# A change to a kernel

A Trainium2 kernel in Tile. Each change is traced through the code before it is run; then its result is given, and at the end why.

## The inputs

The reference program's inputs, by name, type and shape:

~~~text
x: float32 [32, 64, 128]
ctx_1024: float32 [32, 1601, 128]
mask_BxS2_bk0: bool [32, 1601]
L0_xattn_ln_x_g: float32 [128]
L0_xattn_ln_x_b: float32 [128]
L0_xattn_ln_l_g: float32 [128]
L0_xattn_ln_l_b: float32 [128]
L0_xattn_Wq: float32 [128, 1024]
L0_xattn_Wkv: float32 [128, 2048]
L0_xattn_Wout: float32 [1024, 128]
L0_xattn_ln_o_g: float32 [128]
L0_xattn_ln_o_b: float32 [128]
L0_attn_Wq: float32 [128, 128]
L0_attn_bq: float32 [128]
L0_attn_Wk: float32 [128, 128]
L0_attn_bk: float32 [128]
L0_attn_Wv: float32 [128, 128]
L0_attn_bv: float32 [128]
L0_attn_Wo: float32 [128, 128]
L0_attn_bo: float32 [128]
L0_attn_slopes: float32 [16]
L0_ffn_clip_x: float32 [1]
L0_ffn_clip_down: float32 [1]
L0_ffn_w_gate: float32 [352, 128]
L0_ffn_w_up: float32 [352, 128]
L0_ffn_w_down: float32 [128, 352]
~~~

## The kernel

This version passes the check below.

~~~python
from contextlib import ExitStack
from dataclasses import replace
import concourse.bass as bass
import concourse.tile as tile
from concourse import bass_isa, mybir
from concourse._compat import with_exitstack
FP = mybir.dt.float32
U8 = mybir.dt.uint8
I32 = mybir.dt.int32
AF = mybir.ActivationFunctionType
ALU = mybir.AluOpType
AX = mybir.AxisListType
PSUM = bass.MemoryType.PSUM
P = 128
D = 128
B = 32
SL = 64
NP = B // 2
S2 = 1601
SW = 448
CAPS = [448] * 9 + [320] * 8 + [192] * 7 + [64] * 8
H = 16
E = 64
HD = D // H
FI = 352
EPS = 1e-5
BIG = 1e30
MAGIC = 12582912.0
QMAX = 127.0
@with_exitstack
def perceiver_layer(
    ctx: ExitStack,
    tc: tile.TileContext,
    x, context, mask,
    ln_x_g, ln_x_b, ln_l_g, ln_l_b, wq, wkv, wout, ln_o_g, ln_o_b,
    swq, sbq, swk, sbk, swv, sbv, swo, sbo, slopes,
    clip_x, clip_down, w_gate, w_up, w_down,
    out,
):
    nc = tc.nc
    const = ctx.enter_context(tc.tile_pool(name="const", bufs=1))
    prep = ctx.enter_context(tc.tile_pool(name="prep", bufs=1, side="right"))
    early = ExitStack()
    look = early.enter_context(tc.tile_pool(name="look", bufs=1, side="right"))
    small = ctx.enter_context(tc.tile_pool(name="small", bufs=4))
    ps_s = ctx.enter_context(tc.tile_pool(name="ps_s", bufs=3, space=PSUM))
    ps_t = ctx.enter_context(tc.tile_pool(name="ps_t", bufs=2, space=PSUM))
    ps_m = ctx.enter_context(tc.tile_pool(name="ps_m", bufs=3, space=PSUM))
    def bank_t():
        return ps_t.tile([P, 512], FP, tag="t", name="bank_t")
    def bank_m():
        return ps_m.tile([P, 512], FP, tag="m", name="bank_m")
    def bank_s():
        return ps_s.tile([P, 512], FP, tag="s", name="bank_s")
    def piece(eng, shape, src, name, pool=prep, dtype=FP):
        r = pool.tile(shape, dtype, name=name, tag=name)
        eng.dma_start(out=r, in_=src)
        return r
    heads = wkv.rearrange("d (k c f) -> d k c f", k=2, f=P)
    mk = piece(nc.sync, [B, S2], mask, "mk", look, dtype=U8)
    wq_sb = piece(nc.sync, [P, 8, P], wq.rearrange("d (c f) -> d c f", f=P), "wq_sb", look)
    wk_sb = piece(nc.sync, [P, 8, P], heads[:, 0], "wk_sb", look)
    def row(ap, n=D, name=None):
        return piece(nc.scalar, [P, n], ap.partition_broadcast(P), name, const)
    gl_r, bl_r = row(ln_l_g, name="gl_r"), row(ln_l_b, name="bl_r")
    gx_r, bx_r = row(ln_x_g, name="gx_r"), row(ln_x_b, name="bx_r")
    sw_sb = prep.tile([P, 4, D], FP, name="sw_sb")
    for j, w in enumerate((swq, swk, swv, swo)):
        nc.scalar.dma_start(out=sw_sb[:, j, :], in_=w)
    wv_sb = piece(nc.scalar, [P, 8, P], heads[:, 1], "wv_sb")
    wout_sb = piece(nc.scalar, [P, 8, D], wout.rearrange("(c f) d -> f c d", f=P), "wout_sb")
    sbq_c = piece(nc.scalar, [P, 1], sbq.unsqueeze(1), "sbq_c", const)
    sbk_c = piece(nc.scalar, [P, 1], sbk.unsqueeze(1), "sbk_c", const)
    slo_r = row(slopes, H, name="slo_r")
    sbv_r, sbo_r = row(sbv, name="sbv_r"), row(sbo, name="sbo_r")
    go_r, bo_r = row(ln_o_g, name="go_r"), row(ln_o_b, name="bo_r")
    ones = const.tile([P, P], FP, name="ones")
    nc.vector.memset(ones, 1.0)
    free = const.tile([P, P], FP, name="free")
    nc.vector.tensor_tensor_scan(free, ones, ones, 0.0, ALU.mult, ALU.add)
    square = const.tile([P, 32], FP, name="square")
    nc.vector.transpose(square, free[:, :32])
    own_p = square[:, :1]
    for g in range(1, 4):
        nc.vector.tensor_scalar_add(
            own_p[32 * g : 32 * g + 32], own_p[32 * g : 32 * g + 32], 32.0 * g
        )
    ident = const.tile([P, P], FP, name="ident")
    nc.vector.tensor_scalar(ident, free, own_p, None, ALU.is_equal)
    mhalf = const.tile([P, NP], FP, name="mhalf")
    nc.gpsimd.memset(mhalf, -0.5)
    order = const.tile([1, B], I32, name="order")
    arm = const.tile([1, 1], I32, name="arm")
    most = look.tile([1, B], FP, name="most")
    for cap in sorted(set(CAPS), reverse=True):
        lo = CAPS.index(cap)
        nc.gpsimd.memset(most[:, lo : lo + CAPS.count(cap)], cap * B + B - 0.5)
    back = look.tile([B, S2], FP, name="back")
    units = ones[:B, :1].to_broadcast([B, S2])
    nc.vector.tensor_tensor_scan(back, units, units, float(S2 + 1), ALU.mult, ALU.subtract)
    need = look.tile([B, 1], FP, name="need")
    nc.vector.tensor_tensor_reduce(
        out=back, in0=mk, in1=back, scale=1.0, scalar=0.0,
        op0=ALU.mult, op1=ALU.max, accum_out=need,
    )
    key = look.tile([B, 1], FP, name="key")
    nc.vector.tensor_scalar(key, need, float(B), own_p[:B], ALU.mult, ALU.add)
    bt = bank_t()
    nc.tensor.transpose(bt[:1, :B], key, ident[:B, :B])
    left = look.tile([1, B], FP, name="left")
    nc.vector.tensor_scalar_add(left, bt[:1, :B], -1.0)
    rank = look.tile([1, B], FP, name="rank")
    for r in range(0, B, 8):
        nc.vector.max(out=rank[:, r : r + 8], in_=left)
        if r + 8 < B:
            nc.vector.match_replace(
                out=left, in_to_replace=rank[:, r : r + 8], in_values=left, imm_value=-1.0
            )
    nc.vector.tensor_copy(order, rank)
    nc.vector.tensor_single_scalar(order, order, B - 1, op=ALU.bitwise_and)
    over = look.tile([1, B], FP, name="over")
    nc.vector.tensor_tensor(over, rank, most, ALU.is_gt)
    far = look.tile([1, 1], FP, name="far")
    nc.vector.tensor_reduce(far, over, AX.X, ALU.max)
    nc.vector.tensor_tensor(arm, far, over[:, :1], ALU.add)
    def batch(t, u, engine=mybir.EngineType.SP):
        r = t if u == 0 else B - 1 - t
        return nc.values_load(
            order[:, r : r + 1], engines=[engine], min_val=0, max_val=B - 1,
            skip_runtime_bounds_check_because="five bits of an integer",
        )
    x1 = const.tile([P, NP, D], FP, name="x1")
    def per_tile(st, n):
        return st.unsqueeze(2).to_broadcast([P, n, D])
    def per_col(r, n):
        return r.unsqueeze(1).to_broadcast([P, n, D])
    def normalise(dst, src, n, sq, eng):
        mean = small.tile([P, n], FP, tag=f"mean{n}", name="mean")
        nc.vector.tensor_reduce(mean, src, AX.X, ALU.add)
        nc.vector.tensor_scalar_mul(mean, mean, 1.0 / D)
        eng.tensor_tensor(dst, src, per_tile(mean, n), ALU.subtract)
        nc.scalar.activation(sq, dst, AF.Square)
        rstd = small.tile([P, n], FP, tag=f"rstd{n}", name="rstd")
        nc.vector.tensor_reduce(rstd, sq, AX.X, ALU.add)
        nc.vector.tensor_scalar(rstd, rstd, 1.0 / D, EPS, ALU.mult, ALU.add)
        nc.gpsimd.tensor_tensor(rstd, rstd, mhalf[:, :n], ALU.pow)
        eng.tensor_tensor(dst, dst, per_tile(rstd, n), ALU.mult)
    def affine(dst, n, g, b, eng):
        eng.tensor_tensor(dst, dst, per_col(g, n), ALU.mult)
        eng.tensor_tensor(dst, dst, per_col(b, n), ALU.add)
    turn = [0]
    def evacuate(dst, src):
        turn[0] ^= 1
        if turn[0]:
            nc.scalar.copy(dst, src)
        else:
            nc.vector.tensor_copy(dst, src)
    def transposed(dst, srcs, copy=None):
        n = len(srcs)
        w = srcs[0].shape[0]
        bt = bank_t().rearrange("p (j c) -> p j c", c=P)
        for j, s in enumerate(srcs):
            nc.tensor.transpose(bt[:, j, :w], s, ident[:w, :w])
        (copy or evacuate)(dst, bt[:, :n, :w])
    a_sb = const.tile([P, H, D], FP, name="a_sb")
    b_sb = const.tile([P, H, D], FP, name="b_sb")
    swT = const.tile([P, 4, D], FP, name="swT")
    wqT = look.tile([P, 8, D], FP, name="wqT")
    wkT = look.tile([P, 8, D], FP, name="wkT")
    wvT = prep.tile([P, 8, D], FP, name="wvT")
    def turn_weight(dst, src, c, copy=None):
        transposed(dst[:, c : c + 4, :], [src[:, c + j, :] for j in range(4)], copy)
    def head_products(dst, left, right, scale, g):
        for par in range(2):
            pm = bank_m().rearrange("p (j c) -> p j c", c=D)
            rows = slice(E * par, E * par + E)
            for j in range(4):
                nc.tensor.matmul(
                    pm[:, j, :],
                    lhsT=left[rows, 4 * g + j, :],
                    rhs=right[rows, 4 * g + j, :],
                    start=True,
                    stop=True,
                )
            view = dst.rearrange("p (g j r) c -> p g r j c", g=2, r=2)[:, g, par]
            nc.scalar.mul(view, pm, scale)
    for g in range(2):
        turn_weight(wqT, wq_sb, 4 * g, nc.scalar.copy)
        turn_weight(wkT, wk_sb, 4 * g, nc.vector.tensor_copy)
        head_products(a_sb, wqT, wkT, E ** -0.5, g)
    blk8 = const.tile([P, H // 2], FP, name="blk8")
    sbkx = const.tile([P, H // 2], FP, name="sbkx")
    bias = const.tile([P, H, SL], FP, name="bias")
    def late_constants(k):
        if k == 0:
            for c in (0, 4):
                turn_weight(wvT, wv_sb, c)
        elif k < 3:
            head_products(b_sb, wvT, wout_sb, 1.0, k - 1)
        else:
            turn_weight(swT, sw_sb, 0)
            blk = small.tile([P, H], FP, tag="blk", name="blk")
            nc.vector.tensor_reduce(
                blk, ident.rearrange("p (h d) -> p h d", d=HD), AX.X, ALU.add
            )
            nc.vector.tensor_tensor(blk8, blk[:, : H // 2], blk[:, H // 2 :], ALU.add)
            nc.vector.tensor_scalar(sbkx, blk8, sbk_c, None, ALU.mult)
            dist = small.tile([P, SL], FP, tag="dist", name="dist", bufs=1)
            for r in range(2):
                half = slice(r * SL, (r + 1) * SL)
                nc.vector.tensor_scalar(
                    dist[half], free[half, :SL], own_p[half], float(r * SL),
                    ALU.subtract, ALU.add,
                )
            nc.vector.tensor_tensor(
                bias,
                dist.unsqueeze(1).to_broadcast([P, H, SL]),
                slo_r.unsqueeze(2).to_broadcast([P, H, SL]),
                ALU.mult,
            )
    widths = [min(P, FI - c * P) for c in range((FI + P - 1) // P)]
    NC = len(widths)
    guT = const.tile([P, 2, FI], FP, name="guT")
    dnT = const.tile([P, NC, D], FP, name="dnT")
    x3 = const.tile([P, NP, D], FP, name="x3")
    tops = const.tile([P, NP], FP, name="tops")
    magic = const.tile([P, 1], FP, name="magic")
    nc.gpsimd.memset(magic, -MAGIC)
    clips = []
    for k, clip in enumerate((clip_x, clip_down)):
        c = piece(nc.scalar, [P, 1], clip.partition_broadcast(P), f"clip{k}", const)
        clips.append(c)
    def clip_scales():
        for c in clips:
            nc.scalar.activation(c, c, AF.Exp, scale=-1.0)
            nc.vector.tensor_scalar(c, c, QMAX, QMAX, ALU.mult, ALU.add)
            nc.vector.reciprocal(c, c)
    def ffn_weight(pool, k, c):
        if k < 2:
            w, n = widths[c], D
            src = (w_gate, w_up)[k][c * P : c * P + w, :]
        else:
            w, n = P, FI
            src = w_down
        nat = pool.tile([P, FI], FP, tag="nat", name=f"nat{k}{c}", bufs=1)
        nc.sync.dma_start(out=nat[:w, :n], in_=src)
        nat = nat[:w, :n]
        s = small.tile([P, 1], FP, tag="ws", name="ws")
        nc.vector.tensor_reduce(s[:w], nat, AX.X, ALU.max, apply_absolute_value=True)
        nc.vector.tensor_scalar_mul(s[:w], s[:w], 1.0 / QMAX)
        rs = small.tile([P, 1], FP, tag="wrs", name="wrs")
        nc.vector.reciprocal(rs[:w], s[:w])
        nc.gpsimd.tensor_scalar(nat, nat, rs[:w], QMAX, ALU.mult, ALU.min)
        nc.gpsimd.tensor_scalar(nat, nat, -QMAX - 1.0, MAGIC, ALU.max, ALU.add)
        nc.gpsimd.tensor_scalar(nat, nat, MAGIC, s[:w], ALU.subtract, ALU.mult)
        if k < 2:
            transposed(guT[:, k, c * P : c * P + w].unsqueeze(1), [nat])
        else:
            for j, wj in enumerate(widths):
                bt = bank_t()
                nc.tensor.transpose(bt[:wj, :D], nat[:, j * P : j * P + wj], ident)
                evacuate(dnT[:wj, j, :], bt[:wj, :D])
    def attention(actx, name, caps):
        keep = actx.enter_context(tc.tile_pool(name=f"keep{name}", bufs=1))
        two = actx.enter_context(tc.tile_pool(name=f"two{name}", bufs=2))
        narrow = max(caps) <= SW
        def cap(t, u):
            return caps[t if u == 0 else B - 1 - t]
        def shape(t, u):
            nt, rest = divmod(cap(t, u) - SL, P)
            return nt, rest, [P] * (1 + nt) + [rest] * (rest > 0), SL + cap(t, u)
        n_max = [max(len(shape(t, u)[2]) for t in range(NP)) for u in range(2)]
        k_max = [max(shape(t, u)[3] for t in range(NP)) for u in range(2)]
        NX, NA = (3, 2) if narrow else (1, 1)
        xns = [
            [keep.tile([P, n_max[u], D], FP, name=f"xn{u}_{i}", tag=f"xn{u}_{i}") for i in range(NX)]
            for u in range(2)
        ]
        addends = [
            [keep.tile([P, k_max[u]], FP, name=f"ad{u}_{i}", tag=f"ad{u}_{i}") for i in range(NA)]
            for u in range(2)
        ]
        vxs = [
            keep.tile([P, H // 2, 2, 2, HD + 1], FP, name=f"vx{i}", tag=f"vx{i}") for i in range(2)
        ]
        lat = [slice(u * SL, (u + 1) * SL) for u in range(2)]
        tok = [lat[1], lat[0]]
        for u in range(2):
            for x_ in xns[u]:
                nc.gpsimd.memset(x_[lat[u], 0, :], 0.0)
                if not narrow:
                    nc.gpsimd.memset(x_[:, n_max[u] - 1, :], 0.0)
            for a_ in addends[u]:
                nc.gpsimd.memset(a_[:, lat[u]], 0.0)
        def clear_values():
            for i in range(2):
                nc.gpsimd.memset(vxs[i], 0.0)
                for r in range(2):
                    nc.gpsimd.memset(vxs[i][r * SL : (r + 1) * SL, :, :, r, HD:], 1.0)
        masks, lns, lnTs, xTs, qTs, oTs, probs, pTs = {}, {}, {}, {}, {}, {}, {}, {}
        def load_x(t, u):
            nc.sync.dma_start(
                out=x1[lat[u], t, :],
                in_=x[bass.ds(batch(t, u), 1)].rearrange("b i d -> (b i) d"),
            )
        def load(t, u):
            r = xns[u][t % NX]
            nt, rest, _, _ = shape(t, u)
            first = S2 - cap(t, u)
            b = batch(t, u)
            rows = context[bass.ds(b, 1)].rearrange("b s d -> (b s) d")
            nc.sync.dma_start(out=r[tok[u], 0, :], in_=rows[first : first + SL])
            lo = first + SL
            if nt:
                nc.sync.dma_start(
                    out=r[:, 1 : 1 + nt, :],
                    in_=rows[lo : lo + nt * P].rearrange("(p n) d -> p n d", n=nt),
                )
            if rest:
                nc.sync.dma_start(out=r[:rest, 1 + nt, :], in_=rows[S2 - rest :])
            m = two.tile([P, cap(t, u)], U8, tag=f"mask{u}", name=f"mask{t}_{u}")
            nc.sync.dma_start(
                out=m,
                in_=mask[bass.ds(b, 1)].rearrange("b s -> (b s)")[first:].partition_broadcast(P),
            )
            masks[t, u] = m
        def rstd_of(mv, n, twice=False):
            rstd = small.tile([P, n], FP, tag=f"rstd{n}{name}", name="rstd")
            nc.vector.tensor_scalar(
                rstd, mv[:, :, 1], 1.0 + EPS if twice else 1.0, EPS * EPS if twice else EPS,
                ALU.mult, ALU.add,
            )
            nc.gpsimd.tensor_tensor(rstd, rstd, mhalf[:, :n], ALU.pow)
            return rstd
        def latents(t):
            n = two.tile([P, D], FP, tag="ln", name=f"ln{t}")
            norm1(n, x1[:, t, :], twice=True)
            nc.vector.tensor_tensor(n, n, gl_r, ALU.mult)
            nc.vector.tensor_tensor(n, n, bl_r, ALU.add)
            lns[t] = n
        def latents_T(t):
            lnT = two.tile([P, P], FP, tag="lnT", name=f"lnT{t}")
            transposed(lnT.unsqueeze(1), [lns[t]], nc.scalar.copy)
            lnTs[t] = lnT
        def prepare(t, u):
            nt, rest, tiles, sk = shape(t, u)
            n_all = len(tiles)
            xn = xns[u][t % NX][:, :n_all]
            st = small.tile([P, n_max[u], 6], FP, tag=f"st{name}{u}", name="st")
            mv = small.tile([P, n_max[u], 2], FP, tag=f"mv{name}{u}", name="mv")
            for n in range(n_all):
                nc.vector.bn_stats(out=st[:, n, :], in_=xn[:, n, :])
                nc.vector.bn_aggr(out=mv[:, n, :], in_=st[:, n, :])
            rstd = rstd_of(mv[:, :n_all], n_all)
            shift = small.tile([P, n_max[u]], FP, tag=f"shift{name}{u}", name="shift")
            nc.vector.scalar_tensor_tensor(
                shift[:, :n_all], mv[:, :n_all, 0], -1.0, rstd, ALU.mult, ALU.mult
            )
            for n in range(n_all):
                nc.scalar.activation(
                    xn[:, n, :], xn[:, n, :], AF.Identity,
                    bias=shift[:, n : n + 1], scale=rstd[:, n : n + 1],
                )
            affine(xn, n_all, gx_r, bx_r, nc.vector)
            nc.gpsimd.tensor_copy(xn[lat[u], 0, :], lns[t][lat[u]])
            m, ad = masks.pop((t, u)), addends[u][t % NA]
            lo, hi = SL, SL + nt * P
            nc.gpsimd.tensor_scalar(
                ad[:, tok[u]], m[:, :SL], BIG, -BIG, ALU.mult, ALU.add
            )
            if nt:
                nc.gpsimd.tensor_scalar(
                    ad[:, P : P + nt * P].rearrange("q (n p) -> q n p", p=P),
                    m[:, lo:hi].rearrange("q (p n) -> q n p", n=nt),
                    BIG, -BIG, ALU.mult, ALU.add,
                )
            if rest:
                nc.gpsimd.tensor_scalar(
                    ad[:, P + nt * P : sk], m[:, hi:], BIG, -BIG, ALU.mult, ALU.add
                )
        def keys_T(t, u):
            nt, rest, _, sk = shape(t, u)
            xn = xns[u][t % NX]
            xT = two.tile(
                [P, k_max[u]], FP, tag=f"xT{u}", name=f"xT{t}_{u}", bufs=2 if narrow else 1
            )
            view = xT[:, : (1 + nt) * P].rearrange("p (n c) -> p n c", c=P)
            for n in range(0, 1 + nt, 4):
                e = min(n + 4, 1 + nt)
                transposed(view[:, n:e, :], [xn[:, j, :] for j in range(n, e)], nc.scalar.copy)
            if rest:
                transposed(xT[:, (1 + nt) * P :].unsqueeze(1), [xn[:rest, 1 + nt, :]])
            xTs[t, u] = xT
        def queries(t, h4):
            if h4 == 0:
                qTs[t] = two.tile([P, 2, H, SL], FP, tag="qT", name=f"qT{t}")
            pm = bank_m()
            for j in range(4):
                nc.tensor.matmul(
                    pm[:, j * P : (j + 1) * P], lhsT=a_sb[:, h4 + j, :], rhs=lnTs[t],
                    start=True, stop=True,
                )
            nc.scalar.copy(
                qTs[t][:, :, h4 : h4 + 4, :].rearrange("p u h i -> p h u i"),
                pm.rearrange("p (h u i) -> p h u i", h=4, u=2),
            )
        def logits(t, c, us):
            den = small.tile([P, len(us)], FP, tag=f"den{name}", name="den")
            for i, u in enumerate(us):
                sk = shape(t, u)[3]
                w = qTs[t][:, u, 2 * c : 2 * c + 2, :].rearrange("p h i -> p (h i)")
                s = two.tile(
                    [P, k_max[u]], FP, tag=f"s{u}" if narrow else "s", name=f"s{t}_{u}_{c}",
                    bufs=4 if narrow else 2,
                )[:, :sk]
                pieces = [(k, min(k + 512, sk)) for k in range(0, sk, 512)]
                low = small.tile([P, len(pieces)], FP, tag=f"low{name}{u}", name="low")
                for j, (k, e) in enumerate(pieces):
                    ps = bank_s()
                    nc.tensor.matmul(
                        ps[:, : e - k], lhsT=w, rhs=xTs[t, u][:, k:e], start=True, stop=True
                    )
                    nc.vector.tensor_tensor_reduce(
                        out=s[:, k:e], in0=ps[:, : e - k], in1=addends[u][t % NA][:, k:e],
                        scale=-1.0, scalar=3e38 if j == 0 else low[:, j - 1 : j],
                        op0=ALU.add, op1=ALU.min, accum_out=low[:, j : j + 1],
                    )
                nc.scalar.activation(
                    s, s, AF.Exp, bias=low[:, len(pieces) - 1 :], scale=-1.0,
                    accum_out=den[:, i : i + 1],
                )
                probs[t, u, c] = s
            rden = small.tile([P, len(us)], FP, tag=f"rden{name}", name="rden")
            nc.vector.reciprocal(rden, den)
            for i, u in enumerate(us):
                s = probs[t, u, c]
                nc.vector.tensor_scalar_mul(s, s, rden[:, i : i + 1])
        def turned(t, c, u):
            nt, rest, tiles, _ = shape(t, u)
            n_all = len(tiles)
            odd = c % 2
            if not odd:
                pTs[t, u, c] = two.tile(
                    [P, n_max[u], 2, P], FP, tag=f"pT{u}" if narrow else "pT",
                    name=f"pT{t}_{u}_{c}", bufs=2 if narrow else 1,
                )
            pT = pTs[t, u, c - odd]
            if 2 * n_all <= 4:
                if odd:
                    bt = bank_t()[:, : 2 * n_all * P].rearrange("p (n o c) -> p n o c", o=2, c=P)
                    for o in range(2):
                        s = probs.pop((t, u, c - 1 + o))
                        for n in range(n_all):
                            nc.tensor.transpose(
                                bt[:, n, o, :], s[:, n * P : (n + 1) * P], ident
                            )
                    nc.scalar.copy(pT[:, :n_all], bt)
                return
            s = probs.pop((t, u, c))
            for n in range(0, 1 + nt, 4):
                e = min(n + 4, 1 + nt)
                bt = bank_t().rearrange("p (j c) -> p j c", c=P)
                for j in range(n, e):
                    nc.tensor.transpose(bt[:, j - n, :], s[:, j * P : (j + 1) * P], ident)
                nc.scalar.copy(pT[:, n:e, odd, :], bt[:, : e - n, :])
            if rest:
                bt = bank_t()
                nc.tensor.transpose(bt[:rest, :P], s[:, (1 + nt) * P :], ident)
                evacuate(pT[:rest, 1 + nt, odd, :], bt[:rest, :P])
        def attend(t, c, u):
            if t not in oTs:
                oTs[t] = two.tile(
                    [P, H, 2, SL], FP, tag="oT", name=f"oT{t}", bufs=2 if narrow else 1
                )
            pT = pTs.pop((t, u, c))
            po = bank_m()
            xn = xns[u][t % NX]
            tiles = shape(t, u)[2]
            for n, k in enumerate(tiles):
                nc.tensor.matmul(
                    po[:, : 2 * P], lhsT=xn[:k, n, :],
                    rhs=pT[:k, n].rearrange("p o c -> p (o c)"),
                    start=(n == 0), stop=(n == len(tiles) - 1),
                )
            nc.vector.tensor_copy(
                oTs[t][:, 2 * c : 2 * c + 4, u, :],
                po[:, : 2 * P].rearrange("p (h i) -> p h i", i=SL),
            )
        def norm1(dst, src, twice=False):
            st = small.tile([P, 1, 6], FP, tag="st1", name="st1")
            nc.vector.bn_stats(out=st[:, 0, :], in_=src)
            mv = small.tile([P, 1, 2], FP, tag="mv1", name="mv1")
            nc.vector.bn_aggr(out=mv[:, 0, :], in_=st[:, 0, :])
            rstd = rstd_of(mv, 1, twice)
            nc.vector.tensor_scalar(dst, src, mv[:, 0, 0:1], rstd, ALU.subtract, ALU.mult)
        own = {}
        def project(t, part, parts=2):
            if part == 0:
                own[t] = bank_m()
            pm, oT = own[t], oTs[t]
            for h in range(H // parts * part, H // parts * (part + 1)):
                nc.tensor.matmul(
                    pm[:, :D], lhsT=oT[:, h].rearrange("p u i -> p (u i)"), rhs=b_sb[:, h, :],
                    start=(h == 0), stop=(h == H - 1),
                )
            if part < parts - 1:
                return
            oTs.pop(t)
            o = two.tile([P, D], FP, tag="o", name=f"o{t}")
            norm1(o, pm[:, :D])
            nc.vector.tensor_tensor(o, o, go_r, ALU.mult)
            nc.vector.tensor_tensor(o, o, bo_r, ALU.add)
            nc.vector.tensor_tensor(x1[:, t, :], x1[:, t, :], o, ALU.add)
            xl = two.tile([P, D], FP, tag="xl", name=f"xl{t}")
            norm1(xl, x1[:, t, :])
            own[t] = xl
        def self_T(t):
            xlT = two.tile([P, 2, 2, SL], FP, tag="xlT", name=f"xlT{t}")
            bt = bank_t()
            nc.tensor.transpose(bt[:, :P], own[t], ident)
            nc.scalar.copy(
                xlT,
                bt[:, :P].rearrange("p (u i) -> p u i", u=2).unsqueeze(2)
                .to_broadcast([P, 2, 2, SL]),
            )
            own[t] = xlT
        def self_qkv(t):
            xlT = own[t]
            pm = bank_m()
            nc.tensor.matmul(pm[:, :P], lhsT=swT[:, 0, :], rhs=xlT[:, :, 0, :], start=True, stop=True)
            nc.tensor.matmul(pm[:, P : 2 * P], lhsT=swT[:, 1, :], rhs=xlT[:, :, 0, :], start=True, stop=True)
            pv = pm[:, 2 * P :]
            for u in range(2):
                nc.tensor.matmul(
                    pv[:, u * D : (u + 1) * D],
                    lhsT=xlT[:, u].rearrange("p r i -> p (r i)"),
                    rhs=swT[:, 2, :], start=True, stop=True,
                )
            q = two.tile([P, P], FP, tag="q", name=f"q{t}")
            nc.vector.tensor_scalar(q, pm[:, :P], sbq_c, HD ** -0.5, ALU.add, ALU.mult)
            kx = two.tile([P, 2, H // 2, SL], FP, tag="kx", name=f"kx{t}")
            for h in range(H // 2):
                nc.scalar.activation(
                    kx[:, :, h, :], pm[:, P : 2 * P].rearrange("p (u k) -> p u k", u=2),
                    AF.Identity, bias=sbkx[:, h : h + 1], scale=blk8[:, h : h + 1],
                )
            for r in range(2):
                half = slice(r * SL, (r + 1) * SL)
                nc.vector.tensor_tensor(
                    vxs[t % 2][half, :, :, r, :HD],
                    pv[half].rearrange("p (u j r d) -> p r j u d", u=2, r=2, d=HD)[:, r],
                    sbv_r[half].rearrange("p (j r d) -> p r j d", r=2, d=HD)[:, r]
                    .unsqueeze(2).to_broadcast([SL, H // 2, 2, HD]),
                    ALU.add,
                )
            own[t] = q, kx
        def self_softmax(t):
            q, kx = own[t]
            ps = [bank_s(), bank_s()]
            for g in range(2):
                half = slice(g * SL, (g + 1) * SL)
                for u in range(2):
                    nc.tensor.matmul(
                        ps[g][u * SL : (u + 1) * SL, :],
                        lhsT=q[half, u * SL : (u + 1) * SL],
                        rhs=kx[half, u].rearrange("p h k -> p (h k)"),
                        start=True, stop=True,
                    )
            p = two.tile([P, H, SL], FP, tag="p", name=f"p{t}", bufs=1)
            stat = small.tile([P, H], FP, tag="stat", name="stat")
            for g in range(2):
                hs = slice(g * 8, g * 8 + 8)
                nc.vector.tensor_tensor(
                    p[:, hs], ps[g].rearrange("p (h k) -> p h k", k=SL), bias[:, hs], ALU.add
                )
                nc.vector.tensor_reduce(stat[:, hs], p[:, hs], AX.X, ALU.max)
                nc.vector.tensor_tensor(
                    p[:, hs], p[:, hs],
                    stat[:, hs].unsqueeze(2).to_broadcast([P, 8, SL]), ALU.subtract,
                )
                nc.scalar.activation(p[:, hs], p[:, hs], AF.Exp)
            own[t] = p
        def self_pT(t):
            pf = own[t].rearrange("p h k -> p (h k)")
            pT = two.tile([P, H // 2, P], FP, tag="spT", name=f"spT{t}", bufs=1)
            for j in range(0, H // 2, 4):
                transposed(
                    pT[:, j : j + 4, :],
                    [pf[:, (j + i) * P : (j + i + 1) * P] for i in range(4)],
                    nc.scalar.copy,
                )
            own[t] = pT
        def self_values(t):
            pT = own[t]
            W = 4 * (HD + 1)
            pc = bank_m()
            for j in range(H // 2):
                nc.tensor.matmul(
                    pc[:, j * W : (j + 1) * W],
                    lhsT=pT[:, j, :], rhs=vxs[t % 2][:, j].rearrange("p u r d -> p (u r d)"),
                    start=True, stop=True,
                )
            cx = two.tile([P, D], FP, tag="cx", name=f"cx{t}")
            rs = small.tile([P, H // 2, 2], FP, tag="rs", name="rs")
            for u in range(2):
                half = slice(u * SL, (u + 1) * SL)
                mine = pc[half, : H // 2 * W].rearrange(
                    "p (j u r d) -> p u j r d", u=2, r=2, d=HD + 1
                )[:, u]
                nc.vector.reciprocal(rs[half], mine[:, :, :, HD])
                nc.vector.tensor_tensor(
                    cx[half].rearrange("p (j r d) -> p j r d", r=2, d=HD),
                    mine[:, :, :, :HD],
                    rs[half].unsqueeze(3).to_broadcast([SL, H // 2, 2, HD]),
                    ALU.mult,
                )
            own[t] = cx
        def self_cT(t):
            cT = two.tile([P, P], FP, tag="cT", name=f"cT{t}")
            transposed(cT.unsqueeze(1), [own[t]], nc.scalar.copy)
            own[t] = cT
        def self_out(t):
            po = bank_m()
            nc.tensor.matmul(po[:, :D], lhsT=own.pop(t), rhs=swT[:, 3, :], start=True, stop=True)
            o = two.tile([P, D], FP, tag="so", name=f"so{t}")
            nc.vector.tensor_tensor(o, po[:, :D], sbo_r, ALU.add)
            nc.vector.tensor_tensor(x1[:, t, :], x1[:, t, :], o, ALU.add)
            norm1(x3[:, t, :], x1[:, t, :])
            nc.vector.tensor_reduce(
                tops[:, t : t + 1], x3[:, t, :], AX.X, ALU.max, apply_absolute_value=True
            )
        if narrow:
            steps = [(t, c, (0, 1)) for t in range(NP) for c in range(H // 2)]
        else:
            steps = [(t, c, (u,)) for t in range(NP) for u in range(2) for c in range(H // 2)]
        CH = len(steps) // NP
        later = {}
        def at(step, f, *args):
            later.setdefault(step, []).append((f, args))
        for i, (t, c, us) in enumerate(steps):
            for u in us:
                at(i + 2, turned, t, c, u)
                if c % 2:
                    at(i + 3 + (u if narrow else 0), attend, t, c - 1, u)
        for t in range(NP):
            s0, e = CH * t, CH * (t + 1)
            chain = (4, 5, 7, 8, 10, 13, 14, 15, 16) if narrow else (4, 5, 9, 10, 12, 16, 17, 18, 19)
            if narrow and t == NP - 1:
                for i in range(4):
                    at(s0 + 5 + 2 * i, project, t, i, 4)
            else:
                at(e + chain[0], project, t, 0)
                at(e + chain[1], project, t, 1)
            for k, f in zip(
                chain[2:],
                (self_T, self_qkv, self_softmax, self_pT, self_values, self_cT, self_out),
            ):
                at(e + k, f, t)
            if t + 1 < NP:
                wait = 0 if narrow else 6
                at(s0 + wait, latents, t + 1)
                at(s0 + wait + 2, latents_T, t + 1)
                for i in range(4):
                    at(e - 6 + i if not narrow else e - 5 + i, queries, t + 1, 4 * i)
            if narrow:
                for u in range(2):
                    if t + 1 < NP:
                        at(s0 + 1 + 2 * u, prepare, t + 1, u)
                        at(s0 + 5 + u, keys_T, t + 1, u)
                    if t + 2 < NP:
                        at(s0 + 5, load_x, t + 2, u)
                        at(s0 + 5, load, t + 2, u)
            else:
                for u in range(2):
                    if t + 1 < NP:
                        at(s0 + 2, load_x, t + 1, u)
                    if (t, u) != (NP - 1, 1):
                        nxt = (t + u, 1 - u)
                        at(s0 + 8 * u + 3, load, *nxt)
                        at(s0 + 8 * u + 5, prepare, *nxt)
                        at(s0 + 8 * u + 6, keys_T, *nxt)
        for k in range(4):
            at(1 + k, late_constants, k)
        at(1, clear_values)
        at(CH + 1, clip_scales)
        for i, kc in enumerate([(k, c) for k in range(2) for c in range(NC)] + [(2, 0)]):
            at(CH + 2 + 2 * i, ffn_weight, two, *kc)
        start = [(0, 0), (0, 1)] if narrow else [(0, 0)]
        for u in range(2):
            load_x(0, u)
        for t, u in start:
            load(t, u)
        if narrow:
            for u in range(2):
                load_x(1, u)
                load(1, u)
        latents(0)
        latents_T(0)
        for i in range(4):
            queries(0, 4 * i)
        for t, u in start:
            prepare(t, u)
            keys_T(t, u)
        for i in range(max(later) + 1):
            if i < len(steps):
                logits(*steps[i])
            for f, args in later.get(i, ()):
                f(*args)
    early.close()
    which = nc.values_load(
        arm, min_val=0, max_val=2, skip_runtime_bounds_check_because="a sum of two booleans"
    )
    for k in tc.Switch(which, 3):
        with ExitStack() as actx:
            attention(actx, "abc"[k], (CAPS, [SW] * B, [S2] * B)[k])
    with ExitStack() as fctx:
        ff = fctx.enter_context(tc.tile_pool(name="ff", bufs=1))
        fw = fctx.enter_context(tc.tile_pool(name="fw", bufs=2))
        def act_scale(top, cl, name):
            mx = ff.tile([P, 1], FP, name=f"mx_{name}", tag=f"mx_{name}")
            nc.vector.tensor_reduce(mx, top, AX.X, ALU.max)
            s = ff.tile([P, 1], FP, name=f"s_{name}", tag=f"s_{name}")
            nc.gpsimd.partition_all_reduce(s, mx, P, bass_isa.ReduceOp.max)
            nc.vector.tensor_tensor(s, s, cl, ALU.mult)
            rs = ff.tile([P, 1], FP, name=f"rs_{name}", tag=f"rs_{name}")
            nc.vector.reciprocal(rs, s)
            return s, rs
        def rounded(dst, src, rs):
            nc.vector.tensor_scalar(dst, src, rs, QMAX, ALU.mult, ALU.min)
            nc.vector.tensor_scalar(dst, dst, -QMAX - 1.0, MAGIC, ALU.max, ALU.add)
        s_x, rs_x = act_scale(tops, clips[0], "x")
        TB = 512
        NB = NP * P // TB
        hT = [
            ff.tile([P, NC, TB], FP, name=f"hT{i}", tag=f"hT{i}") for i in range(NB)
        ]
        mxs = ff.tile([P, NB * NC], FP, name="mxs")
        nc.gpsimd.memset(mxs, 0.0)
        for i in range(NB):
            xi = x3[:, 4 * i : 4 * i + 4, :]
            rounded(xi, xi, rs_x)
            xqT = fw.tile([P, 4, P], FP, tag="xqT", name="xqT")
            transposed(
                xqT, [xi[:, j, :] for j in range(4)],
                lambda dst, src: nc.scalar.activation(dst, src, AF.Identity, bias=magic),
            )
            rhs = xqT.rearrange("p t c -> p (t c)")
            for c, w in enumerate(widths):
                ps = [bank_s(), bank_s()]
                for k in range(2):
                    nc.tensor.matmul(
                        ps[k][:w, :], lhsT=guT[:, k, c * P : c * P + w], rhs=rhs,
                        start=True, stop=True,
                    )
                h = hT[i][:w, c, :]
                sg = fw.tile([P, TB], FP, tag="sg", name="sg")
                nc.scalar.activation(sg[:w], ps[0][:w, :], AF.Silu, scale=s_x[:w])
                nc.vector.scalar_tensor_tensor(
                    h, ps[1][:w, :], s_x[:w], sg[:w], ALU.mult, ALU.mult
                )
                nc.vector.tensor_reduce(
                    mxs[:w, i * NC + c : i * NC + c + 1], h, AX.X, ALU.max,
                    apply_absolute_value=True,
                )
        s_h, rs_h = act_scale(mxs, clips[1], "h")
        for i in range(NB):
            for c, w in enumerate(widths):
                h = hT[i][:w, c, :]
                rounded(h, h, rs_h[:w])
                nc.scalar.activation(h, h, AF.Identity, bias=magic[:w])
            for j in range(4):
                t = 4 * i + j
                pm = bank_m()
                for c, w in enumerate(widths):
                    nc.tensor.matmul(
                        pm[:, :D], lhsT=hT[i][:w, c, j * P : (j + 1) * P], rhs=dnT[:w, c, :],
                        start=(c == 0), stop=(c == NC - 1),
                    )
                y = fw.tile([P, D], FP, tag="y", name="y", bufs=8)
                nc.vector.scalar_tensor_tensor(
                    y, pm[:, :D], s_h, x1[:, t, :], ALU.mult, ALU.add
                )
                for u, q in enumerate((nc.sync, nc.scalar)):
                    engine = (mybir.EngineType.SP, mybir.EngineType.Activation)[u]
                    dst = out[bass.ds(batch(t, u, engine), 1)].rearrange("b i d -> (b i) d")
                    dst = replace(dst, dep_tracking_offset=(2 * t + u) * SL * D)
                    q.dma_start(out=dst, in_=y[u * SL : (u + 1) * SL, :])
_INS = [
    "x", "ctx_1024", "mask_BxS2_bk0",
    "L0_xattn_ln_x_g", "L0_xattn_ln_x_b", "L0_xattn_ln_l_g", "L0_xattn_ln_l_b",
    "L0_xattn_Wq", "L0_xattn_Wkv", "L0_xattn_Wout", "L0_xattn_ln_o_g", "L0_xattn_ln_o_b",
    "L0_attn_Wq", "L0_attn_bq", "L0_attn_Wk", "L0_attn_bk", "L0_attn_Wv", "L0_attn_bv",
    "L0_attn_Wo", "L0_attn_bo", "L0_attn_slopes",
    "L0_ffn_clip_x", "L0_ffn_clip_down", "L0_ffn_w_gate", "L0_ffn_w_up", "L0_ffn_w_down",
]
_OUTS = [((B, SL, D), "float32")]
def kernel(**inputs):
    import numpy as _np
    import concourse.bacc as _bacc
    import concourse.tile as _tile
    from concourse import mybir as _mybir
    from concourse.bass_utils import run_bass_kernel_spmd as _run
    nc = _bacc.Bacc("TRN2", target_bir_lowering=False, num_devices=1)
    arrays, args = {}, []
    for name in _INS:
        a = _np.ascontiguousarray(inputs[name])
        arrays[f"in_{name}_dram"] = a
        args.append(nc.dram_tensor(f"in_{name}_dram", a.shape, _mybir.dt.from_np(a.dtype), kind="ExternalInput").ap())
    for i, (shape, dtype) in enumerate(_OUTS):
        dt = _mybir.dt.from_np(_np.dtype(dtype))
        args.append(nc.dram_tensor(f"out_{i}_dram", shape, dt, kind="ExternalOutput").ap())
    with _tile.TileContext(nc) as tc:
        perceiver_layer(tc, *args)
    r = _run(nc, [arrays], core_ids=[0])
    got = tuple(r.results[0][f"out_{i}_dram"] for i in range(len(_OUTS)))
    return got[0]
~~~

## The check

Each version is built for the chip and then run in the instruction-level simulator with its race detector on. The run must end, and the outputs must be finite and agree with the reference within bounds. A version can fail by a data race, a semaphore race, a deadlock, NaN or inf, wrong values, a read of memory that it has not written, or a refusal by the build. The simulator fills memory that was never written with NaN and refuses most reads of bytes that still belong to an earlier tile. Tile gives a tile its slot at its first write; tiles of one tag take their slots in the order in which the code first writes them, while other ready work may be reordered; a deadlock over slots is found when the kernel is built.

## Change 1, to the kernel above

~~~diff
--- before.py
+++ after.py
@@ -711,7 +711,7 @@
         arm, min_val=0, max_val=2, skip_runtime_bounds_check_because="a sum of two booleans"
     )
     for k in tc.Switch(which, 3):
-        with ExitStack() as actx:
+        with ExitStack() as actx, tc.manual_schedule():
             attention(actx, "abc"[k], (CAPS, [SW] * B, [S2] * B)[k])
     with ExitStack() as fctx:
         ff = fctx.enter_context(tc.tile_pool(name="ff", bufs=1))
~~~

### Trace

1. The diff has one hunk with one changed line. `with ExitStack() as actx:` becomes `with ExitStack() as actx, tc.manual_schedule():` around `attention(...)`, inside `for k in tc.Switch(which, 3)`. No tile, tag, shape, index or engine call changes. What changes is who decides instruction order for all three arms: "a" (CAPS), "b" ([448]*32) and "c" ([1601]*32). The rotating tags affected are those of pools `two`, `small`, `ps_s`, `ps_t` and `ps_m`. The body of `manual_schedule` is not printed; its name says that the written order stands instead of the scheduler's order.

2. Question: does any tag need more live tiles than `bufs` when the code order is taken literally? A tile takes its slot at first write and gives it back after its last accessor. If that accessor stands later in the code than the write needing the slot, only reordering makes the code work. The driver is `logits(*steps[i])` first, then `for f, args in later.get(i, ())`.

3. `bank_m`, 3 slots. `own[t] = bank_m()` is held from `project` part 0 to the last part. In the narrow arms, local step 4 runs attend, project 0 and a `queries`; step 5 runs attend and then project 1. The other banks are each evacuated in the call that writes them. For t = 15 the parts are at 125, 127, 129 and 131, with one bank held and the others taken one at a time. At most two are live, so this closes. `bank_t` is evacuated at once everywhere. `self_softmax` takes two `bank_s` of three, which also closes.

4. Narrow tag `s{u}`, `bufs=4 if narrow else 2`. `turned` is registered at `i + 2`, and when `2 * n_all <= 4` an even c is read only in the odd call, at even step + 3. At step 3, tiles 0, 1, 2 and 3 are written before `turned` releases 0 and 1. That is four live against four slots, so it just fits. At step 4 the live tiles are 2, 3 and 4. A middle trip (step 67, even tile 64) gives the same count.

5. Other narrow tags. `mask{u}`: loads 0 and 1 fill two slots, `prepare` of t+1 ends at local step 3, and `load` of t+2 is at local step 5. `xT{u}`: t+1 is written at local 5 and 6 while t is still read, two of two. `qT` likewise holds two. These close, so arms "a" and "b" show no shortage.

6. Wide arm "c": `max(caps)` is 1601 > 448, so `narrow` is false, the tag is the single `"s"`, and `bufs` is 2. Shape: divmod(1537, 128) gives nt = 12, rest = 1, 14 tiles, sk = 1665. Steps are (0,0,0), (0,0,1), (0,0,2), and so on, each with one u.
   Trip 0: logits writes s0. Trip 1: logits writes s1. Trip 2: logits runs first and writes s2, while `turned(0,0,0)` stands in `later[2]`, after it. s0 is still to be read by those transposes, so three tiles are needed against two slots.

7. Question: could per-engine queues still free s0, with the vector engine waiting while the tensor engine runs ahead to `turned`? In `logits` of trip 2, pieces are 0–512, 512–1024, 1024–1536 and 1536–1665, four in all, each taking a `bank_s` from three slots. The first `tensor_tensor_reduce` writes `s[:, k:e]` and waits for s0's slot. The tensor engine can issue three matmuls; the fourth needs a bank whose only reader is that held reduction. The transposes of s0 are behind the fourth matmul. The Trainium skill's page "TensorE: Matmul & The Clock Gate" says that only weight loads are pulled ahead and matmuls stay in program order, a transpose being a matmul. The cycle is closed: reduction → transposes of s0 → fourth matmul → reduction.

8. Does it matter that `arm` may not select "c"? All arms are traced and scheduled at build, and a slot deadlock is found there. In the earlier version the transposes of `turned(0,0,0)` were ready work that could be placed ahead of the write of s2, which explains why two slots sufficed.

9. Remaining wide tags: `pT` with bufs=1 has `attend` registered before the next even `turned` in the same step, and `xT{u}` with one slot is rewritten at s0+6 or s0+14, after its last logits. Both close.

10. Weighing: dependencies and semaphores are still derived from accesses, so no race or wrong value is indicated. The one fault is the shortage of `"s"` in arm "c" at trip 2, certain if written order is kept. The forecast is a deadlock over slots found at build; the residual doubt is the unprinted body of `manual_schedule`.

Verdict before the run: it deadlocks (chance of passing: 8 in 100).

### Result

The version deadlocked.

~~~text
DeadlockException: Deadlock detected!
Tile bank_s_17091 (needed by I-17092, InstMatmult from kernel.py::420) is waiting for a slot of tag 's' of pool 'ps_s' (bufs=3); all of that tag's slots are held by bank_s_17082, bank_s_17085, bank_s_17088.
Tile s0_0_2_17080 (needed by I-17084, InstCustomDveAnt from kernel.py::423) is waiting for a slot of tag 's' of pool 'twoc' (bufs=2); all of that tag's slots are held by s0_0_0_17024, s0_0_1_17043.
If the tiles on a line above must be live at the same time, raise bufs= for their tag or give some of them another tag.
  line 812, in kernel: with _tile.TileContext(nc) as tc:
~~~

## Trying a fix

Steps 6 and 7 found this: s0_0_2 waits at line 423 on s0_0_0 and s0_0_1, and the fourth matmul on three bank_s tiles. Wide transposes must come one trip earlier, without more space. Step 9 omits one-slot oT: the next attend precedes project at e + 4; that is mended too.

~~~diff
--- before.py
+++ after.py
@@ -640,10 +640,10 @@
         for i, (t, c, us) in enumerate(steps):
             for u in us:
-                at(i + 2, turned, t, c, u)
+                at(i + (2 if narrow else 1), turned, t, c, u)
                 if c % 2:
-                    at(i + 3 + (u if narrow else 0), attend, t, c - 1, u)
+                    at(i + (3 + u if narrow else 2), attend, t, c - 1, u)
         for t in range(NP):
             s0, e = CH * t, CH * (t + 1)
-            chain = (4, 5, 7, 8, 10, 13, 14, 15, 16) if narrow else (4, 5, 9, 10, 12, 16, 17, 18, 19)
+            chain = (4, 5, 7, 8, 10, 13, 14, 15, 16) if narrow else (1, 2, 9, 10, 12, 16, 17, 18, 19)
             if narrow and t == NP - 1:
                 for i in range(4):
~~~

Trip 1 now transposes s0 before trip 2 writes s2, so two slots do. The attend at i + 2 still precedes the next even turned, so one pT suffices. The last attend is at e + 1, projects follow at e + 1 and e + 2, and the next oT is written at e + 3. No space is added and narrow arms stay as they were. The remaining risk is an uncounted tag or a scheduler rule not printed; a pass is likely. Chance of passing: 86 in 100.

The patched version passed the check.

The run confirms that all three arms build under `tc.manual_schedule()`. It does not show which arm `arm` selected when the version ran, so it does not show that arm "c" was executed. The patched version was not run on a chip. The patch cures the fault for the check and keeps all of change 1. It gives up one trip of distance between `logits` and its transposes in arm "c", and moves both `project` parts 3 trips earlier. The patch was not run without its `chain` line, so the `oT` shortage is not proven.

## Why change 1 failed

The rule that decides the case: when the order is fixed, a tile's last reader must be able to run before the write that needs its slot. It cannot when it stands behind that write on the same engine, or behind an instruction of its own engine that waits, directly or through another tile, for that write. Here the transposes of s0 stand behind the fourth matmul, which waits for a bank that only the held reductions free. The driver puts them there by calling `logits` before the `later` entries of the same trip. Before change 1 the scheduler was free to place those ready transposes ahead of the write, which is what let two slots suffice.

On a chip. The build stops while the instructions are being ordered, so no program exists and nothing reaches a chip.

The trace in hindsight. The forecast of a deadlock at build was right. Steps 6 and 7 decided it: two slots, four pieces and three banks match both lines of the message.

Step 9, "Remaining wide tags", leaves out `oT`, which has one slot in arm "c". In the failing version the `attend` for t+1, c = 0, u = 0 and `project(t, 0)` both fall at e+4. The attends are registered first, and `project(t, 1)` is at e+5, behind the four matmuls of that trip's `logits`. Written order thus needs two `oT` tiles against one slot.

Step 10, "The one fault is the shortage of `"s"`", does not hold against that count. The `oT` shortage is likely a second block, but no run showed it alone; the patched version moves the projects ahead of the next `oT` write.

Step 2 says that when the last accessor stands later in the code, "only reordering makes the code work". That is too strict: the accessor may be on another engine whose queue is free to run ahead. The message shows the tensor engine past the held I-17084 and waiting at I-17092. Step 7 asks the right question, whether that queue is blocked too.

Step 1 guessed at the unprinted `manual_schedule` from its name, and step 10 kept that as its doubt; the deadlock supports the guess. Step 8's question is settled: pool `twoc` shows that arm "c" was scheduled at build.

To carry over. When a change fixes instruction order over code with rotating tags, count for every arm that is built, including rarely taken ones, the live tiles per tag in written order against its `bufs`, and look where the last reader stands relative to the next write. Where the count exceeds `bufs`, follow the engine queues to see whether the last reader can still run first.
